# A change to a kernel

A Trainium2 kernel in raw Bass. Each change is traced through the code before it is run; then its result is given, and at the end why.

## The inputs

From the reference program:

~~~python
kernel_name = 'mk_adj_seq_d4_adj_r2_19ef88'
~~~

The reference program's inputs, by name, type and shape:

~~~text
x: float32 [128, 128, 256]
adj: float32 [128, 128, 128]
L0_gnn_Wq: float32 [256, 256]
L0_gnn_bq: float32 [256]
L0_gnn_Wk: float32 [256, 256]
L0_gnn_bk: float32 [256]
L0_gnn_Wv: float32 [256, 256]
L0_gnn_bv: float32 [256]
L0_gnn_Wo: float32 [256, 256]
L0_gnn_bo: float32 [256]
L0_gnn_gamma: float32 [256]
L0_gnn_beta: float32 [256]
L1_gnn_fc_w: float32 [256, 256]
L1_gnn_fc_b: float32 [256]
L1_gnn_q_w: float32 [1, 256]
L1_gnn_q_b: float32 [1]
L1_gnn_k_w: float32 [1, 256]
L1_gnn_k_b: float32 [1]
L2_gnn_W_q: float32 [256, 256]
L2_gnn_b_q: float32 [256]
L2_gnn_W_k: float32 [256, 256]
L2_gnn_b_k: float32 [256]
L2_gnn_W_v: float32 [256, 256]
L2_gnn_b_v: float32 [256]
L2_gnn_w_g: float32 [512]
L2_gnn_b_g: float32 []
L3_gnn_W_fc: float32 [256, 256]
L3_gnn_b_fc: float32 [256]
L3_gnn_w_q: float32 [256, 1]
L3_gnn_b_q: float32 [1]
L3_gnn_w_k: float32 [256, 1]
L3_gnn_b_k: float32 [1]
~~~

## The kernel

This version passes the check below. Parts that the changes do not touch are left out, as marked.

~~~python
import concourse.bass as bass
from concourse import mybir
from contextlib import ExitStack
F32 = mybir.dt.float32
F32R = mybir.dt.float32r
ALU = mybir.AluOpType
ACT = mybir.ActivationFunctionType
AX = mybir.AxisListType
P = 128
GROUP = 2
HEADS, HEAD_DIM = 8, 32
HALF = 4
UNITS = GROUP * 2
KT = 2
BANKS = 8
ADJ_MIN, ADJ_EPS, LN_EPS, PENALTY, SLOPE = 1e-8, 1e-9, 1e-5, 1e9, 0.01
SCALE = 1.0 / float(HEAD_DIM) ** 0.5
SCORE_BANKS = (0, 1, 2, 3)
# ... lines 19 to 57 stand in the diff
ALL_LAGS = [lag for engine in ENGINES for lag, *_ in ORDER[engine]]
FIRST_LAG, LAST_LAG = min(ALL_LAGS), max(ALL_LAGS)
OTHERS = [key for _, key in FILLS if key[0] not in ("scores", "again")]
BANK = {key: OTHER_BANKS[OTHERS.index(key) % len(OTHER_BANKS)] if key in OTHERS else SCORE_BANKS[0] for key in LAG}
# ... lines 62 to 64 left out
        self.no, self.odd = no, odd
    def wait_former(self, engine, semaphore, per_group, back):
        value = per_group * (self.no - back + 1)
        if not isinstance(value, int) or value > 0:
            engine.wait_ge(semaphore, value)
class Setup:
    def __init__(self, fills):
        self.place, self.before, self.count = {}, {}, [0] * BANKS
        held = {}
        for key, bank in fills:
# ... lines 75 to 80 left out
    def after(self, *key):
        return self.place[key][1]
class Turn:
    def __init__(self, t, odd, groups, base):
        self.t, self.odd, self.groups, self.base = t, odd, groups, base
# ... lines 86 to 88 left out
        for lag, name, where, n in ORDER[engine]:
            if self.holds(self.t, lag):
                yield name, where, n, Group(self.t - lag, (self.odd - lag) % 2)
    def after(self, G, *key):
        b = BANK[key]
        t = G.no + LAG[key]
        more = [ROUND[b].index(k) <= ROUND[b].index(key) for k in ROUND[b]]
        if not isinstance(t, int):
            return t * len(ROUND[b]) + (self.base[b] + sum(more) - sum(LAG[k] for k in ROUND[b]))
        return self.base[b] + sum(min(max(t - LAG[k] + m, 0), self.groups) for k, m in zip(ROUND[b], more))
# ... lines 99 to 107 left out
def build_kernel(nc, ins, out):
    GRAPHS, NODES, DIM = ins["x"].shape
    assert NODES == P and DIM == KT * P and GRAPHS % GROUP == 0
    GROUPS = GRAPHS // GROUP
    WIDE = DIM + 2
# ... lines 113 to 115 left out
    with ExitStack() as ctx:
        def sb(name, shape, dt=F32):
            return ctx.enter_context(nc.sbuf_tensor(name, shape, dt))
        def sem(name):
            return ctx.enter_context(nc.semaphore(name))
        ctx.enter_context(nc.allow_non_contiguous_dma(reason="weight columns, once"))
        banks = ctx.enter_context(nc.psum_tensor("banks", [P, BANKS, 512], F32))
        bank = [banks[:, b, :] for b in range(BANKS)]
        filled = [sem(f"filled{b}") for b in range(BANKS)]
# ... lines 125 to 128 left out
        x_2b = sb("x_2b", [P, 2, GROUP, DIM])
        x_3 = sb("x_3", [P, 2, GROUP, DIM])
        x_out = sb("x_out", [P, GROUP, DIM])
        adj = sb("adj", [P, 2, GROUP, P])
        adj_m = sb("adj_m", [P, 2, GROUP, P])
        adj_n = sb("adj_n", [P, 2, GROUP, P])
        adj_t = sb("adj_t", [P, 2, GROUP, P])
        adj_0 = sb("adj_0", [P, 2, GROUP, P])
        adj_2 = sb("adj_2", [P, 2, GROUP, P])
        penalty = {n: sb(f"penalty_{n}", [P, GROUP, P]) for n in "13"}
        weight_of = {"A": adj_0, "B": adj_2}
        xt_hi = {n: sb(f"xt_hi_{n}", [P, KT, GROUP * P], F32R) for n in "0123"}
        xt_lo = {n: sb(f"xt_lo_{n}", [P, KT, GROUP * P], F32R) for n in "0123"}
        qt = {s: sb(f"qt_{s}", [P, 2, KT, GROUP * P]) for s in "AB"}
        kt = {s: sb(f"kt_{s}", [P, 2, KT, GROUP * P]) for s in "AB"}
        v = {"A": sb("v_A", [P, 2, GROUP, DIM]), "B": sb("v_B", [P, 2, GROUP, WIDE])}
# ... lines 145 to 159 stand in the diff
        f_neg_max = {n: sb(f"f_neg_max_{n}", [P, GROUP]) for n in "13"}
# ... lines 161 to 164 left out
        rstd = sb("rstd", [P, GROUP])
# ... lines 166 to 174 stand in the diff
        SOURCE = {"q0": "L0_gnn_Wq", "k0": "L0_gnn_Wk", "v0": "L0_gnn_Wv", "o0": "L0_gnn_Wo", "f1": "L1_gnn_fc_w",
                  "q2": "L2_gnn_W_q", "k2": "L2_gnn_W_k", "v2": "L2_gnn_W_v", "f3": "L3_gnn_W_fc"}
# ... lines 177 to 180 left out
        bias_cols = {n: sb(f"bias_{n}", [P, KT]) for n in ("q0", "k0", "q2", "k2")}
# ... lines 182 to 185 left out
        soul_w = sb("soul_w", [P, KT, 2])
# ... lines 187 to 193 stand in the diff
        setup_act, setup_dve = sem("setup_act"), sem("setup_dve")
        xt_hi_ready = {n: sem(f"xt_hi_ready_{n}") for n in "0123"}
        xt_ready = {n: sem(f"xt_ready_{n}") for n in "0123"}
        qt_ready = {s: sem(f"qt_ready_{s}") for s in "AB"}
        kt_ready = {s: sem(f"kt_ready_{s}") for s in "AB"}
# ... lines 199 to 217 stand in the diff
        qk_ready = {n: sem(f"qk_ready_{n}") for n in "13"}
# ... lines 219 to 225 left out
        adjt_ready = sem("adjt_ready")
# ... lines 227 to 234 stand in the diff
            return ins[name].partition_broadcast(P)
        small = [(bias_cols["q0"][:, :], column("L0_gnn_bq")), (bias_cols["k0"][:, :], column("L0_gnn_bk")),
# ... lines 237 to 253 left out
        both = range(KT)
        ACT_STEPS = ([("hi", n, k) for n in TURNED for k in both] + [("w3_t", "", k) for k in both]
                     + [("hi", n, "all") for n in DIRECT] + [("hi", "soul", "all")]
# ... lines 257 to 264 stand in the diff
        SETUP_DONE = len(DVE_STEPS)
        setup_fills = []
        for i, key in enumerate(["t_q0", "t_k0", "t_v0", "t_o0", "t_f1", "t_f3", "qk1", "qk3", "c1", "c3", "out_bias"]):
# ... lines 268 to 280 left out
        def last_reader(key, g):
# ... lines 282 to 292 stand in the diff
                return v_ready[stream], V_PARTS[stream] * g + n + 1
            if name in ("q", "k"):
                return (qt_ready if name == "q" else kt_ready)[stream], KT * (g + 1)
            if name == "fc":
                return fp_ready[where], GROUP * g + n + 1
# ... lines 298 to 310 stand in the diff
                pe.wait_ge(*last_reader(former, g))
        def cols(n, width=P):
            return slice(n * width, (n + 1) * width)
# ... lines 314 to 333 left out
        def _(pool):
            pool.memset(ident[:, :], 0.0).then_inc(const_ready, 1)
            pool.wait_ge(const_ready, 1)
            pool.affine_select(out=ident[:, :], in_=ident[:, :], compare_op=ALU.not_equal, fill=1.0,
# ... lines 338 to 352 stand in the diff
            def make_penalty(layer, source, G):
                G.wait_former(pool, masked[layer], GROUP, 1)
                pool.wait_ge(adj_m_ready if source is adj_m else adj_n_ready, G.no + 1)
# ... lines 356 to 414 left out
        def _(act):
# ... lines 416 to 423 left out
            for k in range(KT):
                b = setup.bank("t_f3", k)
                act.wait_ge(filled[b], setup.after("t_f3", k))
                act.activation(w3_t[:, k, :], bank[b][:, 0:DIM], ACT.Copy
                               ).then_inc(setup_act, 1)
# ... lines 429 to 435 stand in the diff
                    act.wait_ge(filled[b], setup.after("qk" + n, k))
                    act.activation(w_hi["f" + n][:, k, DIM:WIDE], bank[b][:, 0:2], ACT.Copy, scale=-1.0
                                   ).then_inc(setup_act, 1)
            def turn(turn):
                for name, where, n, G in turn.steps("scalar"):
                    key = (name, where, n)
                    if key in BANK:
# ... lines 443 to 450 stand in the diff
                        act.wait_ge(filled[b], turn.after(G, *key))
# ... lines 452 to 459 stand in the diff
                                       ).then_inc(xt_hi_ready[where], 1)
                    elif name == "k":
# ... lines 462 to 491 left out
                    elif name == "turn_p":
                        act.wait_ge(filled[b], turn.after(G, *key))
                        act.activation(fpt[where][:, :, :].rearrange("p g n -> p (g n)"), bank[b][:, 0:GROUP * P],
# ... lines 495 to 502 stand in the diff
        def _(dve):
            def low_part(out_tile, src, hi_tile):
                return dve.tensor_tensor(out_tile, src, hi_tile.bitcast(F32), ALU.subtract)
            dve.wait_ge(raw_landed, 16 * len(RAW_ORDER))
            for n in TURNED:
                for k in range(KT):
                    b = setup.bank("t_" + n, k)
                    dve.wait_ge(setup_act, act_step["hi", n, k])
                    low_part(w_lo[n][:, k, 0:DIM], bank[b][:, 0:DIM], w_hi[n][:, k, 0:DIM]
                             ).then_inc(setup_dve, 1)
            for n in DIRECT:
                dve.wait_ge(setup_act, act_step["hi", n, "all"])
# ... lines 515 to 523 stand in the diff
                    dve.wait_ge(setup_act, act_step["hi", "qk" + n, k])
                    dve.scalar_tensor_tensor(w_lo["f" + n][:, k, DIM:WIDE], bank[b][:, 0:2], -1.0,
                                             w_hi["f" + n][:, k, DIM:WIDE].bitcast(F32), ALU.mult, ALU.subtract
                                             ).then_inc(setup_dve, 1)
            dve.memset(soul_b[:, 1:2], 0.0).then_inc(setup_dve, 1)
# ... lines 529 to 536 stand in the diff
                dve.tensor_tensor(qk_b[n][:, :], bank[b][:, 0:2], qk_b[n][:, :], ALU.add
                                  ).then_inc(setup_dve, 1)
                dve.wait_ge(setup_dve, dve_step["sum", n, ""])
                dve.tensor_scalar(qk_b[n][:, :], qk_b[n][:, :], -1.0, None, ALU.mult).then_inc(setup_dve, 1)
            b = setup.bank("out_bias", 0)
            dve.wait_ge(filled[b], setup.after("out_bias", 0))
# ... lines 543 to 549 stand in the diff
                b = BANK[key]
# ... lines 551 to 581 left out
            def turn(turn):
                for name, where, n, G in turn.steps("vector"):
# ... lines 584 to 586 left out
                    if name == "max":
                        dve.wait_ge(filled[SCORE_BANKS[0]], turn.after(G, "scores", where, 0))
                        dve.tensor_reduce(least[where][:, n, :], bank[SCORE_BANKS[n]].rearrange("p (u m) -> p u m", u=UNITS),
# ... lines 590 to 625 stand in the diff
                        else:
# ... lines 627 to 640 left out
                    elif name == "norm":
# ... lines 642 to 644 left out
                        for g in range(GROUP):
                            dve.wait_ge(centred, GROUP * G.no + g + 1)
                            x = x_1[:, G.odd, g, :]
# ... lines 648 to 657 stand in the diff
                        low_part(xt_lo[where][:, :, :].rearrange("p k n -> p (k n)"), bank[b][:, :],
# ... lines 659 to 666 left out
                    elif name == "mix":
# ... lines 668 to 681 stand in the diff
        @block.tensor
        def _(pe):
# ... lines 684 to 733 left out
            def row_group(r, n=HEAD_DIM):
                return slice(r * HEAD_DIM, r * HEAD_DIM + n)
            def scores(s, G, turn):
# ... lines 737 to 747 stand in the diff
                    g, half = divmod(u, 2)
                    for r in range(HALF):
                        last = pe.matmul(bank[SCORE_BANKS[r]][:, cols(u)], left[row_group(r), G.odd, half, cols(g)],
# ... lines 751 to 773 stand in the diff
            def use(s, G, to):
                pe.wait_ge(v_ready[s], V_PARTS[s] * (G.no + 1))
                pe.wait_ge(weighed[s], HALF * (G.no + 1))
                for u in range(UNITS):
                    g, half = divmod(u, 2)
                    for r in range(HALF):
                        head = (half * HALF + r) * HEAD_DIM
                        last = pe.matmul(to[row_group(r), cols(u)], v[s][:, G.odd, g, head:head + HEAD_DIM],
                                         weights[s][:, r, cols(u)], start=True, stop=True)
# ... lines 783 to 790 stand in the diff
                    key = (name, where, n)
# ... lines 792 to 803 left out
            def other(name, layer, n, G, to):
                if name == "use":
# ... lines 806 to 814 stand in the diff
# ... lines 815 to 843 left out
                if name == "out_proj":
                    pe.wait_ge(ot_lo_ready, G.no + 1)
                    return three_pass(to[:, 0:DIM],
# ... lines 847 to 856 stand in the diff
# ... lines 857 to 865 left out
                if name == "mix":
                    pe.wait_ge(fpt_ready[layer], G.no + 1)
                    for g in range(GROUP):
                        last = pe.matmul(to[:, cols(g, DIM)], fpt[layer][:, g, :], fp[layer][:, g, 0:DIM],
# ... lines 870 to 881 stand in the diff
# ... lines 882 to 902 left out
~~~

## The check

Each version is built for the chip and then run in the instruction-level simulator with its race detector on. The run must end, and the outputs must be finite and agree with the reference within bounds. A version can fail by a data race, a semaphore race, a deadlock, NaN or inf, wrong values, a read of memory that it has not written, or a refusal by the build. The simulator fills memory that was never written with NaN and refuses most reads of bytes that still belong to an earlier tile.

## Change 1, to the kernel above

~~~diff
--- before.py
+++ after.py
@@ -19,39 +19,40 @@
 OTHER_BANKS = (4, 5, 6, 7)
 ORDER = {
     "tensor": [
-        (4, "mask", "3", 0), (3, "scores", "B", 0), (1, "den", "A", 0), (1, "use", "A", 0), (0, "v", "0", 0),
-        (4, "turn_p", "3", 0), (0, "q", "0", 0), (4, "mix", "3", 0), (1, "out_proj", "0", 0), (2, "turn_x", "2", 0),
-        (3, "turn_max", "B", 0), (1, "out_proj", "0", 1), (3, "again", "B", 0), (3, "shift", "B", 0),
-        (0, "k", "0", 0), (2, "k", "2", 0), (2, "q", "2", 0), (1, "turn_x", "1", 0), (0, "scores", "A", 0),
-        (3, "den", "B", 0), (3, "use", "B", 0), (1, "fc", "1", 0), (1, "fc", "1", 1), (3, "turn_back", "2", 0),
-        (2, "v", "2", 0), (1, "mask", "1", 0), (0, "adj_t", "", 0), (3, "turn_x", "3", 0), (2, "v", "2", 1),
-        (0, "turn_max", "A", 0), (0, "again", "A", 0), (0, "shift", "A", 0), (3, "fc", "3", 0), (1, "turn_p", "1", 0),
-        (3, "fc", "3", 1), (2, "turn_rows", "2", 0), (1, "mix", "1", 0), (-1, "turn_x", "0", 0)],
+        (2, "turn_x", "2", 0), (0, "q", "0", 0), (1, "out_proj", "0", 0), (1, "out_proj", "0", 1), (2, "k", "2", 0),
+        (0, "scores", "A", 0), (3, "use", "B", 0), (3, "den", "B", 0), (2, "q", "2", 0), (3, "turn_den", "B", 0),
+        (1, "turn_x", "1", 0), (2, "v", "2", 0), (3, "turn_back", "2", 0), (2, "v", "2", 1), (1, "fc", "1", 0),
+        (1, "fc", "1", 1), (0, "adj_t", "", 0), (3, "turn_x", "3", 0), (0, "turn_max", "A", 0), (1, "mask", "1", 0),
+        (2, "turn_rows", "2", 0), (0, "again", "A", 0), (0, "shift", "A", 0), (3, "fc", "3", 0), (3, "fc", "3", 1),
+        (0, "v", "0", 0), (-1, "turn_x", "0", 0), (3, "mask", "3", 0), (2, "scores", "B", 0), (0, "den", "A", 0),
+        (0, "use", "A", 0), (3, "turn_p", "3", 0), (-1, "k", "0", 0), (1, "turn_p", "1", 0), (3, "mix", "3", 0),
+        (0, "wide", "A", 0), (2, "turn_max", "B", 0), (1, "mix", "1", 0), (2, "again", "B", 0), (2, "shift", "B", 0)],
     "vector": [
-        (3, "heads", "B", 0), (0, "max", "A", 2), (0, "max", "A", 3), (1, "qk", "1", 0), (3, "turn_back", "2", 0),
-        (0, "max_parts", "A", 0), (1, "mask", "1", 0), (0, "turn_max", "A", 0), (3, "turn_x", "3", 0),
-        (2, "ac", "2", 0), (0, "weigh", "A", 0), (0, "weigh", "A", 1), (0, "weigh", "A", 2), (3, "qk", "3", 0),
-        (0, "weigh", "A", 3), (1, "mix", "1", 0), (-1, "turn_x", "0", 0), (3, "mask", "3", 0), (2, "max", "B", 0),
-        (2, "max", "B", 1), (0, "heads", "A", 0), (2, "max", "B", 2), (2, "max", "B", 3), (0, "split", "A", 0),
-        (2, "max_parts", "B", 0), (3, "mix", "3", 0), (0, "out_proj", "0", 0), (2, "turn_max", "B", 0),
-        (1, "turn_x", "2", 0), (0, "out_proj", "0", 1), (2, "weigh", "B", 0), (2, "weigh", "B", 1),
-        (0, "norm", "", 0), (2, "weigh", "B", 2), (2, "weigh", "B", 3), (0, "turn_x", "1", 0), (-1, "max", "A", 0),
-        (-1, "max", "A", 1)],
+        (1, "out_proj", "0", 1), (0, "max", "A", 0), (1, "norm", "", 0), (0, "max", "A", 1), (3, "turn_den", "B", 0),
+        (0, "max", "A", 2), (1, "turn_x", "1", 0), (3, "turn_back", "2", 0), (0, "max", "A", 3),
+        (0, "max_parts", "A", 0), (1, "qk", "1", 0), (2, "ac", "2", 0), (3, "turn_x", "3", 0), (1, "mask", "1", 0),
+        (0, "weigh", "A", 0), (0, "weigh", "A", 1), (3, "qk", "3", 0), (0, "weigh", "A", 2), (0, "weigh", "A", 3),
+        (3, "mask", "3", 0), (-1, "turn_x", "0", 0), (2, "max", "B", 0), (2, "max", "B", 1), (0, "den", "A", 0),
+        (2, "max", "B", 2), (2, "max", "B", 3), (2, "max_parts", "B", 0), (3, "mix", "3", 0), (0, "wide", "A", 0),
+        (1, "mix", "1", 0), (0, "split", "A", 0), (2, "weigh", "B", 0), (1, "turn_x", "2", 0), (2, "weigh", "B", 1),
+        (0, "out_proj", "0", 0), (2, "weigh", "B", 2), (2, "weigh", "B", 3)],
     "scalar": [
-        (1, "fc", "1", 1), (2, "v", "2", 0), (3, "turn_x", "3", 0), (0, "adj_t", "", 0), (2, "v", "2", 1),
-        (1, "exp", "1", 0), (0, "soft", "A", 0), (0, "soft", "A", 1), (3, "fc", "3", 0), (1, "turn_p", "1", 0),
-        (0, "soft", "A", 2), (3, "fc", "3", 1), (0, "soft", "A", 3), (2, "turn_rows", "2", 0), (-1, "turn_x", "0", 0),
-        (3, "exp", "3", 0), (3, "turn_p", "3", 0), (0, "split", "A", 0), (-1, "v", "0", 0), (-1, "q", "0", 0),
-        (1, "turn_x", "2", 0), (2, "soft", "B", 0), (2, "soft", "B", 1), (2, "soft", "B", 2), (2, "soft", "B", 3),
-        (-1, "k", "0", 0), (1, "k", "2", 0), (1, "q", "2", 0), (0, "turn_x", "1", 0), (0, "fc", "1", 0)],
+        (3, "soft", "B", 2), (3, "soft", "B", 3), (0, "q", "0", 0), (3, "use", "B", 0), (3, "den", "B", 0),
+        (2, "k", "2", 0), (2, "q", "2", 0), (1, "turn_x", "1", 0), (2, "v", "2", 0), (2, "v", "2", 1),
+        (1, "fc", "1", 0), (1, "fc", "1", 1), (0, "adj_t", "", 0), (3, "turn_x", "3", 0), (0, "turn_max", "A", 0),
+        (0, "soft", "A", 0), (0, "soft", "A", 1), (3, "fc", "3", 0), (0, "soft", "A", 2), (3, "fc", "3", 1),
+        (0, "soft", "A", 3), (2, "turn_rows", "2", 0), (-1, "turn_x", "0", 0), (0, "v", "0", 0), (3, "exp", "3", 0),
+        (1, "exp", "1", 0), (0, "use", "A", 0), (3, "turn_p", "3", 0), (-1, "k", "0", 0), (1, "turn_p", "1", 0),
+        (2, "turn_max", "B", 0), (0, "split", "A", 0), (2, "soft", "B", 0), (1, "turn_x", "2", 0),
+        (2, "soft", "B", 1)],
     "gpsimd": [
-        (0, "bias", "0", 0), (1, "bias", "1", 0), (3, "bias", "3", 0), (1, "adj_n", "", 0), (2, "penalty", "3", 0),
-        (0, "rstd", "", 0), (1, "bias", "2", 0), (-1, "adj_m", "", 0), (1, "adj_2", "", 0), (0, "penalty", "1", 0)],
+        (-1, "bias", "0", 0), (1, "adj_n", "", 0), (2, "bias", "3", 0), (-1, "adj_m", "", 0), (-1, "penalty", "1", 0),
+        (-1, "rstd", "", 0), (-1, "bias", "1", 0), (-1, "adj_2", "", 0), (1, "penalty", "3", 0), (0, "bias", "2", 0)],
     "sync": [
-        (-1, "load", "", 0), (4, "store", "", 0)],
+        (5, "store", "", 0), (-1, "load", "", 0)],
 }
 ENGINES = ("tensor", "vector", "scalar", "gpsimd", "sync")
-FILL_NAMES = ("scores", "again", "turn_max", "use", "den", "adj_t", "turn_x", "k", "q", "v", "fc", "mask", "turn_p",
+FILL_NAMES = ("scores", "again", "turn_max", "use", "den", "wide", "turn_den", "adj_t", "turn_x", "k", "q", "v", "fc", "mask", "turn_p",
               "mix", "turn_rows", "out_proj", "turn_back")
 FILLS = [(lag, (name, where, n)) for lag, name, where, n in ORDER["tensor"] if name in FILL_NAMES]
 LAG = {key: lag for lag, key in FILLS}
@@ -145,15 +146,19 @@
         scratch = sb("scratch", [P, 5120])
         weights = {s: sb(f"weights_{s}", [P, HALF, UNITS * P]) for s in "AB"}
         least = {s: sb(f"least_{s}", [P, HALF, UNITS]) for s in "AB"}
-        least_parts = {s: sb(f"least_parts_{s}", [P, HALF, HEAD_DIM], F32R) for s in "AB"}
+        top = sb("top", [P, HALF, UNITS])
+        least_cols = {s: sb(f"least_cols_{s}", [P, HALF, HEAD_DIM]) for s in "AB"}
         least_rows = {s: sb(f"least_rows_{s}", [P, UNITS, P], F32R) for s in "AB"}
-        inv_den = {s: sb(f"inv_den_{s}", [P, GROUP * DIM]) for s in "AB"}
-        ot = {s: sb(f"ot_{s}", [P, GROUP, DIM]) for s in "AB"}
+        heads = {s: sb(f"heads_{s}", [P, GROUP, DIM]) for s in "AB"}
+        inv_den = sb("inv_den", [P, P])
+        den_rows = sb("den_rows", [P, P])
+        inv_head = sb("inv_head", [P, UNITS, HALF])
+        ot = sb("ot", [P, GROUP, DIM])
         ot_hi = sb("ot_hi", [P, GROUP, DIM], F32R)
         ot_lo = sb("ot_lo", [P, GROUP, DIM], F32R)
-        ac_sum = sb("ac_sum", [P, GROUP, 2])
-        ac_cols = sb("ac_cols", [P, GROUP, HALF, 2 * HEAD_DIM], F32R)
-        ac_rows = sb("ac_rows", [P, 2, GROUP * P], F32R)
+        ac = sb("ac", [P, 2, GROUP, 2])
+        c_cols = sb("c_cols", [P, HALF, HEAD_DIM])
+        c_rows = sb("c_rows", [P, P], F32R)
         fp = {n: sb(f"fp_{n}", [P, GROUP, WIDE]) for n in "13"}
         logits = {n: sb(f"logits_{n}", [P, GROUP, P]) for n in "13"}
         fpt = {n: sb(f"fpt_{n}", [P, GROUP, P]) for n in "13"}
@@ -166,9 +171,11 @@
         one, big, adj_eps, ln_eps, minus_half = (
             sb(name, [P, 1]) for name in ("one", "big", "adj_eps", "ln_eps", "minus_half"))
         ident = sb("ident", [P, P])
-        ones = sb("ones", [P, HEAD_DIM])
+        sums = sb("sums", [P, UNITS, HEAD_DIM])
+        spread = sb("spread", [P, UNITS, HALF, HEAD_DIM])
         minus = sb("minus", [P, P], F32R)
-        pick_all = sb("pick_all", [P, UNITS, HALF, 2])
+        minus_row = sb("minus_row", [P, GROUP, P], F32R)
+        pick_all = sb("pick_all", [P, UNITS, HALF])
         pick = sb("pick", [P, UNITS])
         w_hi = {n: sb(f"w_hi_{n}", [P, KT, WIDE], F32R) for n in ("q0", "k0", "v0", "o0", "f1", "q2", "k2", "v2", "f3")}
         w_lo = {n: sb(f"w_lo_{n}", [P, KT, WIDE], F32R) for n in w_hi}
@@ -187,7 +194,7 @@
         soul_b = sb("soul_b", [P, 2])
         rows = {n: sb(f"row_{n}", [P, DIM]) for n in ("gamma", "beta", "b1", "b2", "b3")}
         out_bias = sb("out_bias", [P, DIM])
-        CONSTANTS = 14
+        CONSTANTS = 20
         x_landed, adj_landed, stored = sem("x_landed"), sem("adj_landed"), sem("stored")
         raw_landed, small_landed = sem("raw_landed"), sem("small_landed")
         const_ready = sem("const_ready")
@@ -199,19 +206,20 @@
         v_ready = {s: sem(f"v_ready_{s}") for s in "AB"}
         V_PARTS = {"A": 1, "B": GROUP}
         maxed = {s: sem(f"maxed_{s}") for s in "AB"}
-        least_hi_ready = {s: sem(f"least_hi_ready_{s}") for s in "AB"}
+        topped = sem("topped")
         least_ready = {s: sem(f"least_ready_{s}") for s in "AB"}
         rows_ready = {s: sem(f"rows_ready_{s}") for s in "AB"}
         exped = {s: sem(f"exped_{s}") for s in "AB"}
         weighed = {s: sem(f"weighed_{s}") for s in "AB"}
-        inverted = {s: sem(f"inverted_{s}") for s in "AB"}
-        ot_ready = {s: sem(f"ot_ready_{s}") for s in "AB"}
+        heads_ready = {s: sem(f"heads_ready_{s}") for s in "AB"}
+        inverted, den_rows_ready, head_inverted = sem("inverted"), sem("den_rows_ready"), sem("head_inverted")
+        ot_ready = sem("ot_ready")
         ot_hi_ready, ot_lo_ready = sem("ot_hi_ready"), sem("ot_lo_ready")
         summed, stats_ready, moments_ready = sem("summed"), sem("stats_ready"), sem("moments_ready")
         var_ready, rstd_ready = sem("var_ready"), sem("rstd_ready")
         centred, x1_ready = sem("centred"), sem("x1_ready")
         x2_ready = sem("x2_ready")
-        x3_ready = sem("x3_ready")
+        x3_scaled, x3_ready = sem("x3_scaled"), sem("x3_ready")
         x_biased = {n: sem(f"x_biased_{n}") for n in "0123"}
         out_ready = sem("out_ready")
         fp_ready = {n: sem(f"fp_ready_{n}") for n in "13"}
@@ -227,8 +235,7 @@
         adj_m_ready, adj_n_ready = sem("adj_m_ready"), sem("adj_n_ready")
         one_minus = {n: sem(f"one_minus_{n}") for n in "13"}
         penalty_ready = {n: sem(f"penalty_ready_{n}") for n in "13"}
-        ac_summed, ac_hi_ready, ac_ready, ac_rows_ready = (
-            sem("ac_summed"), sem("ac_hi_ready"), sem("ac_ready"), sem("ac_rows_ready"))
+        ac_ready, c_cols_ready, c_rows_ready = sem("ac_ready"), sem("c_cols_ready"), sem("c_rows_ready")
         def column(name):
             return ins[name].rearrange("(k p) -> p k", p=P)
         def row(name):
@@ -257,8 +264,9 @@
                      + [("hi", "qk" + n, k) for n in "13" for k in both])
         DVE_STEPS = ([("lo", n, k) for n in TURNED for k in both] + [("lo", n, "all") for n in DIRECT]
                      + [("lo", "soul", "all")] + [("lo", "qk" + n, k) for n in "13" for k in both]
-                     + [("zero", "", ""), ("scale", "q0", ""), ("scale", "q2", ""), ("scale", "soul_b", ""),
-                        ("sum", "1", ""), ("neg", "1", ""), ("sum", "3", ""), ("neg", "3", ""), ("out_bias", "", ""), ("pick", "", "")])
+                     + [("zero", "", ""), ("scale", "q0", ""), ("scale", "q2", ""),
+                        ("sum", "1", ""), ("neg", "1", ""), ("sum", "3", ""), ("neg", "3", ""), ("out_bias", "", ""), ("pick", "", ""),
+                        ("minus_row", "", "")])
         STREAM = {"0": "A", "2": "B"}
         act_step = {key: i + 1 for i, key in enumerate(ACT_STEPS)}
         dve_step = {key: i + 1 for i, key in enumerate(DVE_STEPS)}
@@ -282,11 +290,15 @@
             name, where, n = key
             stream = STREAM.get(where)
             if name in ("scores", "again"):
-                return (maxed if name == "scores" else exped)[where], HALF * (g + 1)
+                return (maxed if name == "scores" else weighed)[where], HALF * (g + 1)
             if name == "turn_max":
-                return rows_ready[where], g + 1
-            if name in ("use", "den"):
-                return (ot_ready if name == "use" else inverted)[where], g + 1
+                return rows_ready[where], UNITS * (g + 1)
+            if name == "use":
+                return heads_ready[where], g + 1
+            if name == "den":
+                return (inverted if where == "A" else den_rows_ready), g + 1
+            if name in ("wide", "turn_den"):
+                return (ot_ready if name == "wide" else head_inverted), g + 1
             if name == "adj_t":
                 return adjt_ready, g + 1
             if name == "v":
@@ -298,13 +310,13 @@
             if name == "out_proj":
                 return summed, GROUP * g + n + 1
             if name == "turn_back":
-                return x3_ready, g + 1
+                return x3_scaled, g + 1
             if name == "mask":
                 return masked[where], GROUP * (g + 1)
             if name == "mix":
                 return (x2_ready if where == "1" else out_ready), GROUP * (g + 1)
             return {"turn_x": xt_ready.get(where), "turn_p": fpt_ready.get(where),
-                    "turn_rows": ac_rows_ready}[name], g + 1
+                    "turn_rows": c_rows_ready}[name], g + 1
         def wait_drained(pe, turn, G, *key):
             former, g = turn.former(G, *key)
             if former is not None:
@@ -338,15 +350,22 @@
                                base=0, pattern=[[-1, P]], channel_multiplier=1).then_inc(const_ready, 1)
             for tile, value in ((one, 1.0), (big, PENALTY), (adj_eps, ADJ_EPS), (ln_eps, LN_EPS), (minus_half, -0.5)):
                 pool.memset(tile[:, :], value).then_inc(const_ready, 1)
-            pool.memset(ac_cols[:, :, :, :].bitcast(F32), 1.0).then_inc(const_ready, 1)
+            pool.memset(c_cols[:, :, :], 0.0).then_inc(const_ready, 1)
             for s in "AB":
-                pool.memset(least_parts[s][:, :, :].bitcast(F32), 0.0).then_inc(const_ready, 1)
-            pool.memset(ones[:, :], 1.0).then_inc(const_ready, 1)
+                pool.memset(least_cols[s][:, :, :], 0.0).then_inc(const_ready, 1)
             pool.memset(minus[:, :].bitcast(F32), -1.0).then_inc(const_ready, 1)
-            pool.memset(pick_all[:, :, :, :], 0.0).then_inc(const_ready, 1)
-            pool.wait_ge(const_ready, CONSTANTS - 1)
-            pool.affine_select(out=pick_all[:, :, :, :], in_=pick_all[:, :, :, :], compare_op=ALU.not_equal, fill=1.0,
-                               base=0, pattern=[[-1, UNITS], [-HEAD_DIM, HALF], [-UNITS, 2]], channel_multiplier=1
+            pool.memset(pick_all[:, :, :], 0.0).then_inc(const_ready, 1)
+            pool.memset(spread[:, :, :, :], 0.0).then_inc(const_ready, 1)
+            pool.memset(sums[:, :, :], 0.0).then_inc(const_ready, 1)
+            pool.wait_ge(const_ready, CONSTANTS - 6)
+            part = HEAD_DIM // UNITS
+            for u in range(UNITS):
+                pool.memset(sums[:, u, u * part:(u + 1) * part], 1.0).then_inc(const_ready, 1)
+            pool.affine_select(out=spread[:, :, :, :], in_=spread[:, :, :, :], compare_op=ALU.not_equal, fill=1.0,
+                               base=0, pattern=[[-part, UNITS], [-HEAD_DIM, HALF], [0, HEAD_DIM]], channel_multiplier=1
+                               ).then_inc(const_ready, 1)
+            pool.affine_select(out=pick_all[:, :, :], in_=pick_all[:, :, :], compare_op=ALU.not_equal, fill=1.0,
+                               base=0, pattern=[[-1, UNITS], [-HEAD_DIM, HALF]], channel_multiplier=1
                                ).then_inc(const_ready, 1)
             def everywhere(cell, shape=(P, GROUP, P)):
                 return cell[:, :].unsqueeze(2).broadcast_to(list(shape))
@@ -429,7 +448,7 @@
             for n in DIRECT:
                 act.activation(w_hi[n][:, :, 0:DIM], raw[n], ACT.Copy).then_inc(setup_act, 1)
             act.wait_ge(small_landed, SMALL_DONE)
-            act.activation(w_hi["v2"][:, :, DIM:WIDE], soul_w[:, :, :], ACT.Copy, scale=-1.0).then_inc(setup_act, 1)
+            act.activation(w_hi["v2"][:, :, DIM:WIDE], soul_w[:, :, :], ACT.Copy).then_inc(setup_act, 1)
             for n in "13":
                 for k in range(KT):
                     b = setup.bank("qk" + n, k)
@@ -443,8 +462,29 @@
                         b = BANK[key]
                     if name == "soft":
                         act.wait_ge(filled[SCORE_BANKS[0]], turn.after(G, "again", where, 0))
-                        act.activation(weights[where][:, n, :], bank[SCORE_BANKS[n]][:, :], ACT.Exp, scale=-1.0
-                                       ).then_inc(exped[where], 1)
+                        to = bank[SCORE_BANKS[n]]
+                        if where == "A":
+                            act.activation(to[:, :], to[:, :], ACT.Exp, scale=-1.0).then_inc(exped["A"], 1)
+                        else:
+                            act.wait_ge(ac_ready, G.no + 1)
+                            for g in range(GROUP):
+                                last = act.activation(to[:, cols(g, 2 * P)], to[:, cols(g, 2 * P)], ACT.Exp,
+                                                      bias=ac[:, G.odd, g, 1:2], scale=-1.0)
+                            last.then_inc(exped["B"], 1)
+                    elif name == "turn_max":
+                        act.wait_ge(filled[b], turn.after(G, *key))
+                        for u in range(UNITS):
+                            act.activation(least_rows[where][:, u, :], bank[b][:, 0:P], ACT.Copy,
+                                           scale=pick[:, u:u + 1]).then_inc(rows_ready[where], 1)
+                    elif name == "use":
+                        if where == "A":
+                            G.wait_former(act, ot_ready, 1, 1)
+                        act.wait_ge(filled[b], turn.after(G, *key))
+                        act.activation(heads[where][:, :, :].rearrange("p g d -> p (g d)"), bank[b][:, :], ACT.Copy
+                                       ).then_inc(heads_ready[where], 1)
+                    elif name == "den" and where == "B":
+                        act.wait_ge(filled[b], turn.after(G, *key))
+                        act.activation(den_rows[:, :], bank[b][:, 0:P], ACT.Copy).then_inc(den_rows_ready, 1)
                     elif name == "adj_t":
                         G.wait_former(act, adj0_ready, 1, 2)
                         G.wait_former(act, adj2_ready, 1, 2)
@@ -452,8 +492,8 @@
                         act.activation(adj_t[:, G.odd, :, :].rearrange("p g m -> p (g m)"), bank[b][:, 0:GROUP * P],
                                        ACT.Copy).then_inc(adjt_ready, 1)
                     elif name == "split":
-                        act.wait_ge(ot_ready["A"], G.no + 1)
-                        act.activation(ot_hi[:, :, :], ot["A"][:, :, :], ACT.Copy).then_inc(ot_hi_ready, 1)
+                        act.wait_ge(ot_ready, G.no + 1)
+                        act.activation(ot_hi[:, :, :], ot[:, :, :], ACT.Copy).then_inc(ot_hi_ready, 1)
                     elif name == "turn_x":
                         act.wait_ge(filled[b], turn.after(G, *key))
                         act.activation(xt_hi[where][:, :, :].rearrange("p k n -> p (k n)"), bank[b][:, :], ACT.Copy
@@ -495,8 +535,7 @@
                                        ACT.Copy).then_inc(fpt_ready[where], 1)
                     elif name == "turn_rows":
                         act.wait_ge(filled[b], turn.after(G, *key))
-                        act.activation(ac_rows[:, :, :].rearrange("p r n -> p (r n)"), bank[b][:, :], ACT.Copy
-                                       ).then_inc(ac_rows_ready, 1)
+                        act.activation(c_rows[:, :], bank[b][:, 0:P], ACT.Copy).then_inc(c_rows_ready, 1)
             act.wait_ge(setup_dve, SETUP_DONE)
             run(act, turn)
         @block.vector
@@ -515,9 +554,7 @@
                 low_part(w_lo[n][:, :, 0:DIM], raw[n], w_hi[n][:, :, 0:DIM]).then_inc(setup_dve, 1)
             dve.wait_ge(small_landed, SMALL_DONE)
             dve.wait_ge(setup_act, act_step["hi", "soul", "all"])
-            dve.scalar_tensor_tensor(w_lo["v2"][:, :, DIM:WIDE], soul_w[:, :, :], -1.0,
-                                     w_hi["v2"][:, :, DIM:WIDE].bitcast(F32), ALU.mult, ALU.subtract
-                                     ).then_inc(setup_dve, 1)
+            low_part(w_lo["v2"][:, :, DIM:WIDE], soul_w[:, :, :], w_hi["v2"][:, :, DIM:WIDE]).then_inc(setup_dve, 1)
             for n in "13":
                 for k in range(KT):
                     b = setup.bank("qk" + n, k)
@@ -529,8 +566,6 @@
             for n in ("q0", "q2"):
                 dve.tensor_scalar(bias_cols[n][:, :], bias_cols[n][:, :], -SCALE, None, ALU.mult
                                   ).then_inc(setup_dve, 1)
-            dve.wait_ge(setup_dve, dve_step["zero", "", ""])
-            dve.tensor_scalar(soul_b[:, :], soul_b[:, :], -1.0, None, ALU.mult).then_inc(setup_dve, 1)
             for n in "13":
                 b = setup.bank("c" + n, 0)
                 dve.wait_ge(filled[b], setup.after("c" + n, 0))
@@ -543,7 +578,10 @@
             dve.tensor_tensor(out_bias[:, :], bank[b][:, 0:DIM], out_bias[:, :], ALU.add
                               ).then_inc(setup_dve, 1)
             dve.wait_ge(const_ready, CONSTANTS)
-            dve.tensor_reduce(pick[:, :], pick_all[:, :, :, :].rearrange("p j r c -> p j (r c)"), axis=AX.X, op=ALU.add
+            dve.tensor_reduce(pick[:, :], pick_all[:, :, :], axis=AX.X, op=ALU.add).then_inc(setup_dve, 1)
+            dve.wait_ge(setup_dve, dve_step["pick", "", ""])
+            dve.tensor_tensor(minus_row[:, :, :], pick[:, 0:GROUP].unsqueeze(2).broadcast_to([P, GROUP, P]),
+                              minus[:, :].bitcast(F32).unsqueeze(1).broadcast_to([P, GROUP, P]), ALU.mult
                               ).then_inc(setup_dve, 1)
             def mask(layer, G, turn):
                 key = ("mask", layer, 0)
@@ -590,36 +628,44 @@
                                           axis=AX.X, op=ALU.min).then_inc(maxed[where], 1)
                     elif name == "max_parts":
                         dve.wait_ge(maxed[where], HALF * (G.no + 1))
-                        dve.tensor_copy(least_parts[where][:, :, 0:UNITS], least[where][:, :, :]
-                                        ).then_inc(least_hi_ready[where], 1)
-                        dve.wait_ge(least_hi_ready[where], G.no + 1)
-                        low_part(least_parts[where][:, :, UNITS:2 * UNITS], least[where][:, :, :],
-                                 least_parts[where][:, :, 0:UNITS]).then_inc(least_ready[where], 1)
-                    elif name == "turn_max":
-                        dve.wait_ge(filled[b], turn.after(G, *key))
-                        dve.tensor_tensor(least_rows[where][:, :, :],
-                                          bank[b][:, 0:P].unsqueeze(1).broadcast_to([P, UNITS, P]),
-                                          pick[:, :].unsqueeze(2).broadcast_to([P, UNITS, P]), ALU.mult
-                                          ).then_inc(rows_ready[where], 1)
+                        if where == "A":
+                            dve.tensor_copy(least_cols["A"][:, :, 0:UNITS], least["A"][:, :, :]
+                                            ).then_inc(least_ready["A"], 1)
+                        else:
+                            dve.wait_ge(ac_ready, G.no + 1)
+                            a = ac[:, G.odd, :, 0:1].unsqueeze(1).broadcast_to([P, HALF, GROUP, 2])
+                            dve.tensor_tensor(top[:, :, :].rearrange("p r (g h) -> p r g h", g=GROUP), a,
+                                              least["B"][:, :, :].rearrange("p r (g h) -> p r g h", g=GROUP),
+                                              ALU.subtract).then_inc(topped, 1)
+                            dve.wait_ge(topped, G.no + 1)
+                            dve.tensor_tensor(least_cols["B"][:, :, 0:UNITS].rearrange("p r (g h) -> p r g h", g=GROUP),
+                                              a, top[:, :, :].rearrange("p r (g h) -> p r g h", g=GROUP),
+                                              ALU.subtract).then_inc(least_ready["B"], 1)
                     elif name == "weigh":
                         if n == 0:
                             dve.wait_ge(adj0_ready if where == "A" else adj2_ready, G.no + 1)
                         dve.wait_ge(exped[where], HALF * G.no + n + 1)
-                        w = weights[where][:, n, :].rearrange("p (g h n) -> p g h n", g=GROUP, h=2)
-                        dve.tensor_tensor(w, w, weight_of[where][:, G.odd, :, :].unsqueeze(2).broadcast_to(
-                            [P, GROUP, 2, P]), ALU.mult).then_inc(weighed[where], 1)
-                    elif name == "heads":
-                        b = BANK["den", where, 0]
-                        dve.wait_ge(filled[b], turn.after(G, "den", where, 0))
-                        dve.reciprocal(inv_den[where][:, :], bank[b]).then_inc(inverted[where], 1)
-                        b = BANK["use", where, 0]
-                        dve.wait_ge(filled[b], turn.after(G, "use", where, 0))
-                        dve.wait_ge(inverted[where], G.no + 1)
-                        dve.tensor_tensor(ot[where][:, :, :].rearrange("p g d -> p (g d)"), bank[b], inv_den[where][:, :],
-                                          ALU.mult).then_inc(ot_ready[where], 1)
+                        units = "p (g h n) -> p g h n"
+                        dve.tensor_tensor(weights[where][:, n, :].rearrange(units, g=GROUP, h=2),
+                                          bank[SCORE_BANKS[n]].rearrange(units, g=GROUP, h=2),
+                                          weight_of[where][:, G.odd, :, :].unsqueeze(2).broadcast_to(
+                                              [P, GROUP, 2, P]), ALU.mult).then_inc(weighed[where], 1)
+                    elif name == "den" and where == "A":
+                        dve.wait_ge(filled[b], turn.after(G, *key))
+                        dve.reciprocal(inv_den[:, :], bank[b][:, 0:P]).then_inc(inverted, 1)
+                    elif name == "wide":
+                        dve.wait_ge(heads_ready["A"], G.no + 1)
+                        dve.wait_ge(filled[b], turn.after(G, *key))
+                        dve.tensor_tensor(ot[:, :, :].rearrange("p g d -> p (g d)"), bank[b],
+                                          heads["A"][:, :, :].rearrange("p g d -> p (g d)"), ALU.mult
+                                          ).then_inc(ot_ready, 1)
+                    elif name == "turn_den":
+                        dve.wait_ge(filled[b], turn.after(G, *key))
+                        dve.reciprocal(inv_head[:, :, :], bank[b][:, 0:P].rearrange(
+                            "p (r u e) -> p u r e", r=HALF, u=UNITS)[:, :, :, 0]).then_inc(head_inverted, 1)
                     elif name == "split":
                         dve.wait_ge(ot_hi_ready, G.no + 1)
-                        low_part(ot_lo[:, :, :], ot["A"][:, :, :], ot_hi[:, :, :]).then_inc(ot_lo_ready, 1)
+                        low_part(ot_lo[:, :, :], ot[:, :, :], ot_hi[:, :, :]).then_inc(ot_lo_ready, 1)
                     elif name == "out_proj":
                         if n == 0:
                             dve.wait_ge(x_biased["0"], G.no + 1)
@@ -648,10 +694,15 @@
                             dve.scalar_tensor_tensor(x, x, rstd[:, g:g + 1], rows["beta"][:, :], ALU.mult, ALU.add
                                                      ).then_inc(x1_ready, 1)
                     elif name == "turn_back":
+                        dve.wait_ge(head_inverted, G.no + 1)
+                        dve.wait_ge(filled[b], turn.after(G, *key))
+                        dve.tensor_tensor(x_3[:, G.odd, :, :].rearrange("p g (h r d) -> p (g h) r d", h=2, r=HALF),
+                                          bank[b].rearrange("p (u r d) -> p u r d", u=UNITS, r=HALF),
+                                          inv_head[:, :, :].unsqueeze(3).broadcast_to([P, UNITS, HALF, HEAD_DIM]),
+                                          ALU.mult).then_inc(x3_scaled, 1)
+                        dve.wait_ge(x3_scaled, G.no + 1)
                         dve.wait_ge(x_biased["2"], G.no + 1)
-                        dve.wait_ge(filled[b], turn.after(G, *key))
-                        dve.tensor_tensor(x_3[:, G.odd, :, :].rearrange("p g d -> p (g d)"), bank[b],
-                                          x_2b[:, G.odd, :, :].rearrange("p g d -> p (g d)"), ALU.add
+                        dve.tensor_tensor(x_3[:, G.odd, :, :], x_3[:, G.odd, :, :], x_2b[:, G.odd, :, :], ALU.add
                                           ).then_inc(x3_ready, 1)
                     elif name == "turn_x":
                         dve.wait_ge(xt_hi_ready[where], G.no + 1)
@@ -668,14 +719,12 @@
                         residual(where, G, turn)
                     elif name == "ac":
                         dve.wait_ge(v_ready["B"], GROUP * (G.no + 1))
-                        dve.tensor_tensor(ac_sum[:, :, :], v["B"][:, G.odd, :, DIM:WIDE],
+                        dve.tensor_tensor(ac[:, G.odd, :, :], v["B"][:, G.odd, :, DIM:WIDE],
                                           soul_b[:, :].unsqueeze(1).broadcast_to([P, GROUP, 2]), ALU.add
-                                          ).then_inc(ac_summed, 1)
-                        dve.wait_ge(ac_summed, G.no + 1)
-                        each = ac_sum[:, :, :].unsqueeze(2).broadcast_to([P, GROUP, HALF, 2])
-                        dve.tensor_copy(ac_cols[:, :, :, 0:6:5], each).then_inc(ac_hi_ready, 1)
-                        dve.wait_ge(ac_hi_ready, G.no + 1)
-                        low_part(ac_cols[:, :, :, 2:8:5], each, ac_cols[:, :, :, 0:6:5]).then_inc(ac_ready, 1)
+                                          ).then_inc(ac_ready, 1)
+                        dve.wait_ge(ac_ready, G.no + 1)
+                        dve.tensor_copy(c_cols[:, :, 0:GROUP], ac[:, G.odd, :, 1].unsqueeze(1).broadcast_to(
+                            [P, HALF, GROUP])).then_inc(c_cols_ready, 1)
             dve.wait_ge(setup_dve, SETUP_DONE)
             dve.wait_ge(const_ready, CONSTANTS)
             run(dve, turn)
@@ -737,11 +786,11 @@
                 pe.wait_ge(qt_ready[s], KT * (G.no + 1))
                 pe.wait_ge(kt_ready[s], KT * (G.no + 1))
                 if s == "B":
-                    pe.wait_ge(ac_rows_ready, G.no + 1)
+                    pe.wait_ge(c_rows_ready, G.no + 1)
                 wait_drained(pe, turn, G, "scores", s, 0)
                 last = products(s, G, qt[s], kt[s])
                 if s == "B":
-                    last = outer_terms(G, 0, 1)
+                    last = column_terms()
                 last.then_inc(filled[SCORE_BANKS[0]], 1)
             def products(s, G, left, right):
                 for u in range(UNITS):
@@ -751,23 +800,22 @@
                                          right[row_group(r), G.odd, half, cols(g)], start=(u == 0), stop=False,
                                          skip_group_check=True)
                 return last
-            def outer_terms(G, left, right):
+            def column_terms():
                 for g in range(GROUP):
                     for r in range(HALF):
-                        last = pe.matmul(bank[SCORE_BANKS[r]][:, cols(g, 2 * P)], ac_rows[row_group(r, 4), left, cols(g)],
-                                         ac_rows[row_group(r, 4), right, cols(g)].unsqueeze(1).broadcast_to([4, 2, P]),
+                        part = row_group(r, GROUP)
+                        last = pe.matmul(bank[SCORE_BANKS[r]][:, cols(g, 2 * P)], minus_row[part, g, :],
+                                         c_rows[part, :].unsqueeze(1).broadcast_to([GROUP, 2, P]),
                                          start=False, stop=False, skip_group_check=True)
                 return last
             def again(s, G, turn):
                 wait_drained(pe, turn, G, "again", s, 0)
                 products(s, G, kt[s], qt[s])
-                if s == "B":
-                    outer_terms(G, 1, 0)
             def shift(s, G):
-                pe.wait_ge(rows_ready[s], G.no + 1)
+                pe.wait_ge(rows_ready[s], UNITS * (G.no + 1))
                 for r in range(HALF):
-                    part = row_group(r, 2 * UNITS)
-                    last = pe.matmul(bank[SCORE_BANKS[r]], minus[part, :],
+                    part = row_group(r, UNITS)
+                    last = pe.matmul(bank[SCORE_BANKS[r]][:, :], minus[part, :],
                                      least_rows[s][part, :, :].rearrange("p u n -> p (u n)"),
                                      start=False, stop=True, skip_group_check=True)
                 last.then_inc(filled[SCORE_BANKS[0]], 1)
@@ -783,8 +831,15 @@
                 return last
             def den(s, G, to):
                 pe.wait_ge(weighed[s], HALF * (G.no + 1))
-                for r in range(HALF):
-                    last = pe.matmul(to[row_group(r), :], ones[:, :], weights[s][:, r, :], start=True, stop=True)
+                for u in range(UNITS):
+                    for r in range(HALF):
+                        last = pe.matmul(to[row_group(r), 0:P], sums[:, u, :], weights[s][:, r, cols(u)],
+                                         start=(u == 0), stop=(u == UNITS - 1), skip_group_check=True)
+                return last
+            def wide(to):
+                for u in range(UNITS):
+                    last = pe.matmul(to[:, cols(u)], spread[:, u, :, :].rearrange("p r d -> p (r d)"), inv_den[:, :],
+                                     start=True, stop=True)
                 return last
             def turn(turn):
                 for name, where, n, G in turn.steps("tensor"):
@@ -806,9 +861,15 @@
                     return use(layer, G, to)
                 if name == "den":
                     return den(layer, G, to)
+                if name == "wide":
+                    pe.wait_ge(inverted, G.no + 1)
+                    return wide(to)
+                if name == "turn_den":
+                    pe.wait_ge(den_rows_ready, G.no + 1)
+                    return pe.transpose(to[:, 0:P], den_rows[:, :], ident[:, :])
                 if name == "turn_max":
                     pe.wait_ge(least_ready[layer], G.no + 1)
-                    return pe.transpose(to[:, 0:P], least_parts[layer][:, :, :].rearrange("p r c -> p (r c)").bitcast(F32),
+                    return pe.transpose(to[:, 0:P], least_cols[layer][:, :, :].rearrange("p r c -> p (r c)"),
                                         ident[:, :])
                 if name == "adj_t":
                     pe.wait_ge(adj_landed, 16 * (G.no + 1))
@@ -847,10 +908,10 @@
                                       lambda k: ot_hi[:, n, cols(k)], lambda k: ot_lo[:, n, cols(k)],
                                       lambda k: w_hi["o0"][:, k, 0:DIM], lambda k: w_lo["o0"][:, k, 0:DIM])
                 if name == "turn_back":
-                    pe.wait_ge(ot_ready["B"], G.no + 1)
+                    pe.wait_ge(heads_ready["B"], G.no + 1)
                     for g in range(GROUP):
                         for k in range(KT):
-                            last = pe.transpose(to[:, cols(g * KT + k)], ot["B"][:, g, cols(k)], ident[:, :])
+                            last = pe.transpose(to[:, cols(g * KT + k)], heads["B"][:, g, cols(k)], ident[:, :])
                     return last
                 if name == "mask":
                     pe.wait_ge(qk_ready[layer], G.no + 1)
@@ -870,12 +931,8 @@
                                          start=True, stop=True)
                     return last
                 assert name == "turn_rows"
-                pe.wait_ge(ac_ready, G.no + 1)
-                for side in range(2):
-                    for g in range(GROUP):
-                        last = pe.transpose(to[:, cols(side * GROUP + g)],
-                                            ac_cols[:, g, :, side:2 * HEAD_DIM:2].rearrange("p h c -> p (h c)").bitcast(F32), ident[:, :])
-                return last
+                pe.wait_ge(c_cols_ready, G.no + 1)
+                return pe.transpose(to[:, 0:P], c_cols[:, :, :].rearrange("p r c -> p (r c)"), ident[:, :])
             pe.wait_ge(setup_dve, SETUP_DONE)
             pe.wait_ge(const_ready, CONSTANTS)
             run(pe, turn)
~~~

### Trace

1. Hunks in order.
 - ORDER and FILL_NAMES: new schedule; `wide` and `turn_den` become fills, so the banks 4 to 7 are dealt anew.
 - Buffers: `least_cols`, `top`, `heads`, one `inv_den`, `den_rows`, `inv_head`, one `ot`, `ac`, `c_cols`, `c_rows`; `least_parts`, `ac_sum`, `ac_cols`, `ac_rows` go.
 - Constants: `sums`, `spread`, `minus_row`, smaller `pick_all`; CONSTANTS = 20.
 - Semaphores: `topped`, `heads_ready`, `inverted`, `den_rows_ready`, `head_inverted`, `x3_scaled`, `c_cols_ready`, `c_rows_ready`.
 - DVE_STEPS and `last_reader`; soul signs.
 - Scalar: in-place `soft`, `turn_max`, `use`, `den`. Vector: `max_parts`, `weigh`, `den`, `wide`, `turn_den`, `turn_back`, `ac`. Tensor: `column_terms`, `den`, `wide`, `turn_den`, `turn_rows`.

2. Constants. ident gives 2, five cells 7, `c_cols` 8, two `least_cols` 10, `minus` 11, `pick_all` 12, `spread` 13, `sums` 14. `pool.wait_ge(const_ready, CONSTANTS - 6)` is 14, so every zero fill ends before the slices. Four `sums` slices give 18, two selects 20. That equals CONSTANTS.

3. DVE setup. `("scale", "soul_b", "")` leaves with its instruction; `minus_row` joins after `pick`, and its product waits for `dve_step["pick", "", ""]`. All engines shown reading `pick` or `minus_row` wait for SETUP_DONE. The list and the increments keep the same order.

4. Space. Removed per partition: about 4096 + 4096 + 2048 + 2048 + 1024 + 272 bytes. Added: 4096 + 2048 + 2048 + five near 512 + two of 1024 + small ones, about 13000. The total shrinks.

5. Does stream A compute the same softmax? q carries -SCALE, so the scores are -qk and `least` is -max. `least_cols` column u of block r lands, transposed, on partition 32r+u. `scale=pick[:, u:u + 1]` keeps only partitions with p mod 32 = u; unused columns were zeroed, so no NaN is multiplied by 0. `shift` over four rows adds -least = +max; Exp with scale -1 gives exp(qk - max). `least_rows` now holds one rounded F32R part rather than two, but its error is the same for every key of a query and cancels against `den`.

6. Stream B. `minus_row[p, g, :]` is -1 where p mod 32 = g; `c_rows` partition 32r+g holds c of graph g. Two-row products add -c_j, so `least` = -max(qk + c_j). `top` = a - least, and a - top returns least up to rounding. In `again` the partition is the key, so `bias=ac[:, G.odd, g, 1:2]` adds c_j in full fp32. F32R rounding of c touches only the maximum and cancels. a_i is constant along a query and cancels too. The soul signs flip consistently in `w_hi`, `w_lo` and `soul_b`.

7. Denominators. `sums[:, u, 8u:8u+8]` puts unit u, head r on partitions 32r+8u to 32r+8u+7, all 128 rows of `to[..., 0:P]`. `start=(u == 0)` occurs once per r. Could it clear another r's bits? The Trainium skill's PSUM page limits the clear to the bank times the quadrants written, and each r is its own quadrant. `spread` is 1 at p = 8u+32r, so `wide` copies row 8u+32r of `inv_den` to partitions 32r..32r+31 of columns u, matching `use`.
 For B, the transpose puts queries on partitions; `[:, :, :, 0]` takes e = 0 into (u, r). `turn_back` columns are u*128 + 32r + d, and the x_3 view (g h) r d has strides 256 and 128, so it merges.

8. Operands. ScalarE writes fp32 to PSUM in `soft`, legal. `weigh`, `wide` and `turn_back` each take one PSUM input and one SBUF input; the rule of at most one PSUM tensor input holds. GpSimd touches only SBUF. A `[P, 1]` pointer scale on ACTIVATE is supported by the hardware; whether the builder objects to it with Copy is not shown.

9. In-place exp and bank reuse: can the next scores overwrite before `weigh` reads? `last_reader` for `again` is now `weighed`, HALF * (g + 1). `weigh` waits for `exped` HALF * no + n + 1, so ACT and DVE never share bank n at once. For B the increment rides on the second activation of a strict FIFO queue.

10. `weights` is now written by DVE. Could PE still read group G-1? `weigh` follows `exped`, which follows the fill of `shift`(G); on PE both `den`/`use`(G-1) stand earlier for A and for B, and matmuls complete in program order. Closed by `last.then_inc(filled[SCORE_BANKS[0]], 1)`.

11. Single buffers. `heads["B"]`: ACT waits for the fill of use(G), issued after turn_back(G-1). `heads["A"]`: `G.wait_former(act, ot_ready, 1, 1)`, value G.no. `den_rows` and `inv_den`: their next fill follows turn_den and wide on PE. `ot`: DVE writes wide(G+1) after waiting for its fill, issued on PE after out_proj(G), which waited for `ot_lo_ready` from DVE's `split`(G), which waited for `ot_hi_ready`. `ot_hi`: split(G+1) needs wide(G+1), after out_proj(G) on PE. `c_cols`: DVE max B(G) waited for scores B(G), after turn_rows(G). `c_rows`: turn_rows(G+1) follows scores B(G). `ac` has two slots and weigh B(G) has seen `exped` before ac(G+2).

12. x_3 is written before the wait for `x_biased["2"]`. Does bias3(G-2) still read that slot? DVE mix3(G-2) stands an iteration or more earlier and needs that group's residual input; its wait is in left-out lines. PE's turn_x3(G-2) is behind `xt_ready`. The add reads x_3 after `x3_scaled`.

13. Deadlock by order. Others on PE number 34, dealt modulo 4; the drains were followed. turn_den (8) follows k2 (4); turn_max A (17) follows fc1_0 (13); turn_p1 (29) follows den A (25), which DVE inverts after max B 1, whose scores PE issued earlier; wide (31) follows turn_p3; turn_x2 follows turn_max B. scores A(G+1) needs weighed B(G-2) parts 2 and 3: DVE's out_proj n 0 stands between, and PE issues out_proj before scores A, while ACT's soft B 2 and 3 open its turn. No cycle.

14. GpSimd at turn t: rstd(t+1) waits on DVE turn t+2. DVE turn t+1 needs penalty1(t), penalty3(t-2), bias3(t-2) and adj_2(t-1), all earlier on that queue. Does adj_2(t+1) need adj_n(t+1), which now comes two turns later? Its body is left out; `wait_former(act, adj2_ready, 1, 2)` before writing `adj_t` points to `adj_t` as its source. The store at lag 5 now precedes the load in its turn: store(G) again comes after load(G+5), as with lag 4 after the load.

15. Weighing. No fault was met. The riskiest new access is `weigh` reading PSUM that ACT rewrote in place, closed by the `exped` wait and the `weighed` drain. Remaining doubt lies in left-out GpSimd bodies and the pointer scale under Copy. The forecast is a pass.

Verdict before the run: it passes the check (chance of passing: 77 in 100).

### Result

The version passed the check. It also gave the right result on a Trainium2 chip.

## Why change 1 passed

A near version failed with a data race:

~~~text
PsumBankConflict: PSUM bank conflict (core 0): Activation READ(banks) and the earlier DVE READ(banks) both use PSUM bank 7, partitions 0-31, and nothing orders them: the earlier instruction is DVE instruction #40 and engine Activation is only synchronized with DVE instructions through #39.
Prior Instruction I-1820 : DVE Reciprocal wait:S[filled7]>=4 out=[dt.float32@inv_den_set:[[128, 128], [1, 128]]] in=[dt.float32@banks_set+3584:[[4096, 128], [1, 128]]]  update:S[inverted]++1
[cut]
~~~

From that version to this one:

~~~diff
--- before.py
+++ after.py
@@ -16,35 +16,41 @@
 ADJ_MIN, ADJ_EPS, LN_EPS, PENALTY, SLOPE = 1e-8, 1e-9, 1e-5, 1e9, 0.01
 SCALE = 1.0 / float(HEAD_DIM) ** 0.5
-SLOTS = 8
 SCORE_BANKS = (0, 1, 2, 3)
 OTHER_BANKS = (4, 5, 6, 7)
-def plan():
-    steps = [(-5, "load", "", 0), (0.0, "turn_x", "0", 0), (0.3, "bias", "0", 0), (0.2, "adj_t", "", 0),
-             (0.9, "k", "0", 0), (1.4, "q", "0", 0), (1.9, "v", "0", 0),
-             (7.0, "adj_m", "", 0), (9.4, "penalty", "1", 0), (8.7, "rstd", "", 0), (9.0, "norm", "", 0),
-             (9.6, "turn_x", "1", 0), (9.9, "bias", "1", 0), (10.5, "fc", "1", 0), (10.9, "fc", "1", 1),
-             (11.3, "qk", "1", 0), (11.8, "mask", "1", 0), (12.4, "exp", "1", 0), (13.2, "turn_p", "1", 0),
-             (13.9, "mix", "1", 0), (14.2, "adj_n", "", 0), (15.0, "adj_2", "", 0), (14.8, "turn_x", "2", 0),
-             (15.1, "bias", "2", 0), (15.7, "k", "2", 0), (16.2, "q", "2", 0),
-             (16.7, "v", "2", 0), (17.1, "v", "2", 1), (17.6, "ac", "2", 0), (18.0, "turn_rows", "2", 0),
-             (24.0, "penalty", "3", 0), (28.0, "turn_x", "3", 0), (28.3, "bias", "3", 0),
-             (28.9, "fc", "3", 0), (29.3, "fc", "3", 1), (29.7, "qk", "3", 0), (30.2, "mask", "3", 0),
-             (30.8, "exp", "3", 0), (31.6, "turn_p", "3", 0), (32.3, "mix", "3", 0), (33.1, "store", "", 0)]
-    for s, start in (("A", 2.6), ("B", 22.6)):
-        steps += [(start, "scores", s, 0), (start + 1.1, "max_parts", s, 0), (start + 1.15, "again", s, 0),
-                  (start + 1.5, "turn_max", s, 0), (start + 1.9, "shift", s, 0), (start + 3.0, "use", s, 0),
-                  (start + 3.3, "den", s, 0)]
-        for r in range(HALF):
-            steps += [(start + 0.3 + 0.18 * r, "max", s, r), (start + 2.0 + 0.14 * r, "soft", s, r),
-                      (start + 2.2 + 0.18 * r, "weigh", s, r)]
-    steps += [(6.6, "wide", "A", 0), (7.4, "split", "A", 0), (7.9, "out_proj", "0", 0), (8.2, "out_proj", "0", 1),
-              (26.6, "turn_den", "B", 0), (27.1, "turn_back", "2", 0)]
-    return steps
-LATER = {}
-def order(engine):
-    timed = [(at + LATER.get((engine, name, where), 0), name, where, n) for at, name, where, n in plan()]
-    return [(int(at // SLOTS), name, where, n) for at, name, where, n in sorted(timed, key=lambda step: step[0] % SLOTS)]
+ORDER = {
+    "tensor": [
+        (2, "turn_x", "2", 0), (0, "q", "0", 0), (1, "out_proj", "0", 0), (1, "out_proj", "0", 1), (2, "k", "2", 0),
+        (0, "scores", "A", 0), (3, "use", "B", 0), (3, "den", "B", 0), (2, "q", "2", 0), (3, "turn_den", "B", 0),
+        (1, "turn_x", "1", 0), (2, "v", "2", 0), (3, "turn_back", "2", 0), (2, "v", "2", 1), (1, "fc", "1", 0),
+        (1, "fc", "1", 1), (0, "adj_t", "", 0), (3, "turn_x", "3", 0), (0, "turn_max", "A", 0), (1, "mask", "1", 0),
+        (2, "turn_rows", "2", 0), (0, "again", "A", 0), (0, "shift", "A", 0), (3, "fc", "3", 0), (3, "fc", "3", 1),
+        (0, "v", "0", 0), (-1, "turn_x", "0", 0), (3, "mask", "3", 0), (2, "scores", "B", 0), (0, "den", "A", 0),
+        (0, "use", "A", 0), (3, "turn_p", "3", 0), (-1, "k", "0", 0), (1, "turn_p", "1", 0), (3, "mix", "3", 0),
+        (0, "wide", "A", 0), (2, "turn_max", "B", 0), (1, "mix", "1", 0), (2, "again", "B", 0), (2, "shift", "B", 0)],
+    "vector": [
+        (1, "out_proj", "0", 1), (0, "max", "A", 0), (1, "norm", "", 0), (0, "max", "A", 1), (3, "turn_den", "B", 0),
+        (0, "max", "A", 2), (1, "turn_x", "1", 0), (3, "turn_back", "2", 0), (0, "max", "A", 3),
+        (0, "max_parts", "A", 0), (1, "qk", "1", 0), (2, "ac", "2", 0), (3, "turn_x", "3", 0), (1, "mask", "1", 0),
+        (0, "weigh", "A", 0), (0, "weigh", "A", 1), (3, "qk", "3", 0), (0, "weigh", "A", 2), (0, "weigh", "A", 3),
+        (3, "mask", "3", 0), (-1, "turn_x", "0", 0), (2, "max", "B", 0), (2, "max", "B", 1), (0, "den", "A", 0),
+        (2, "max", "B", 2), (2, "max", "B", 3), (2, "max_parts", "B", 0), (3, "mix", "3", 0), (0, "wide", "A", 0),
+        (1, "mix", "1", 0), (0, "split", "A", 0), (2, "weigh", "B", 0), (1, "turn_x", "2", 0), (2, "weigh", "B", 1),
+        (0, "out_proj", "0", 0), (2, "weigh", "B", 2), (2, "weigh", "B", 3)],
+    "scalar": [
+        (3, "soft", "B", 2), (3, "soft", "B", 3), (0, "q", "0", 0), (3, "use", "B", 0), (3, "den", "B", 0),
+        (2, "k", "2", 0), (2, "q", "2", 0), (1, "turn_x", "1", 0), (2, "v", "2", 0), (2, "v", "2", 1),
+        (1, "fc", "1", 0), (1, "fc", "1", 1), (0, "adj_t", "", 0), (3, "turn_x", "3", 0), (0, "turn_max", "A", 0),
+        (0, "soft", "A", 0), (0, "soft", "A", 1), (3, "fc", "3", 0), (0, "soft", "A", 2), (3, "fc", "3", 1),
+        (0, "soft", "A", 3), (2, "turn_rows", "2", 0), (-1, "turn_x", "0", 0), (0, "v", "0", 0), (3, "exp", "3", 0),
+        (1, "exp", "1", 0), (0, "use", "A", 0), (3, "turn_p", "3", 0), (-1, "k", "0", 0), (1, "turn_p", "1", 0),
+        (2, "turn_max", "B", 0), (0, "split", "A", 0), (2, "soft", "B", 0), (1, "turn_x", "2", 0),
+        (2, "soft", "B", 1)],
+    "gpsimd": [
+        (-1, "bias", "0", 0), (1, "adj_n", "", 0), (2, "bias", "3", 0), (-1, "adj_m", "", 0), (-1, "penalty", "1", 0),
+        (-1, "rstd", "", 0), (-1, "bias", "1", 0), (-1, "adj_2", "", 0), (1, "penalty", "3", 0), (0, "bias", "2", 0)],
+    "sync": [
+        (5, "store", "", 0), (-1, "load", "", 0)],
+}
 ENGINES = ("tensor", "vector", "scalar", "gpsimd", "sync")
-ORDER = {engine: order(engine) for engine in ENGINES}
 FILL_NAMES = ("scores", "again", "turn_max", "use", "den", "wide", "turn_den", "adj_t", "turn_x", "k", "q", "v", "fc", "mask", "turn_p",
               "mix", "turn_rows", "out_proj", "turn_back")
@@ -477,5 +483,5 @@
                         act.activation(heads[where][:, :, :].rearrange("p g d -> p (g d)"), bank[b][:, :], ACT.Copy
                                        ).then_inc(heads_ready[where], 1)
-                    elif name == "den":
+                    elif name == "den" and where == "B":
                         act.wait_ge(filled[b], turn.after(G, *key))
                         act.activation(den_rows[:, :], bank[b][:, 0:P], ACT.Copy).then_inc(den_rows_ready, 1)
@@ -645,5 +651,5 @@
                                           weight_of[where][:, G.odd, :, :].unsqueeze(2).broadcast_to(
                                               [P, GROUP, 2, P]), ALU.mult).then_inc(weighed[where], 1)
-                    elif name == "den":
+                    elif name == "den" and where == "A":
                         dve.wait_ge(filled[b], turn.after(G, *key))
                         dve.reciprocal(inv_den[:, :], bank[b][:, 0:P]).then_inc(inverted, 1)
~~~

The delicate place is `den`, whose name now serves two engines: ScalarE copies stream B's sums into `den_rows`, while VectorE inverts stream A's.

In the near version `order(engine)` gave every engine every step, and both branches read `elif name == "den":`. Each stream's den was therefore read by both engines after the same fill.

The message shows this: DVE `Reciprocal` with `wait:S[filled7]>=4` reads bank 7, and an Activation READ of bank 7 follows, synchronized with DVE only through #39. The Activation instruction is cut, so its being the `den_rows` copy of that fill is likely, not printed. Two waits on one fill order each reader after PE, not against each other.

Here ORDER's scalar list has only `(3, "den", "B", 0)` and its vector list only `(0, "den", "A", 0)`; the branches add `and where == "B"` and `and where == "A"`. One reader per fill remains, and `return (inverted if where == "A" else den_rows_ready), g + 1` names that reader for the next fill.

The deciding rule, from the message and the Trainium skill's PSUM page, is that two engines may not touch one bank and quadrant unordered, two reads included. Either the lists or the guards alone would remove the double read (not run).

The trace in hindsight. The forecast was right. The nearest to the deciding point are step 11, which follows `den_rows` and `inv_den`, and step 13, which has DVE invert den A; neither asked whether ScalarE and VectorE could both read one den fill. Recounted: step 2's 14, 18 and 20; step 4's removal of 13584 bytes against 13024 added; step 13's 34 fills and positions such as den A at 25 and wide at 31. The result settles step 8's doubt over a `[P, 1]` scale under Copy. Steps 12 and 14 rested on left-out lines for the bias, residual and `adj_2` bodies, and step 14 inferred `adj_t` as the source of `adj_2`; the pass shows that no fault was met there, not how those lines read.

To carry over. When one step name is split between ScalarE and VectorE by stream, check each engine's list and branch guard so that each PSUM fill has a single reading engine, and that the drain names that reader; two reads of one bank and quadrant need an order too.
